# A change to a kernel

A Trainium2 kernel in Tile for eight cores. Each change is traced through the code before it is run; then its result is given, and at the end why.

## The inputs

From the reference program:

~~~python
kernel_name = 'mk_prb_d1_jaxref_r8_3ff0d7'
~~~

The reference program's inputs, by name, type and shape, before any split over the cores:

~~~text
L0_attn_x: bfloat16 [2, 1024, 128]
L0_attn_Wq: bfloat16 [128, 128]
L0_attn_bq: bfloat16 [128]
L0_attn_Wk: bfloat16 [128, 32]
L0_attn_bk: bfloat16 [32]
L0_attn_Wv: bfloat16 [128, 32]
L0_attn_bv: bfloat16 [32]
L0_attn_Wo: bfloat16 [128, 128]
L0_attn_bo: bfloat16 [128]
L0_ffn_Wg: bfloat16 [8, 128]
L0_ffn_W1: bfloat16 [8, 256, 128]
L0_ffn_b1: bfloat16 [8, 256]
L0_ffn_W2: bfloat16 [8, 256, 128]
L0_ffn_b2: bfloat16 [8, 256]
L0_ffn_W3: bfloat16 [8, 128, 256]
L0_ffn_b3: bfloat16 [8, 128]
~~~

## The kernel

This version passes the check below.

~~~python
import math
import numpy as np
import concourse.bass as bass
import concourse.tile as tile
from concourse import mybir
from concourse.libnrt import (
    PhysicalAddress,
    get_dma_mask_from_physical,
    logical_to_physical_core_id,
)
BF = mybir.dt.bfloat16
F32 = mybir.dt.float32
F16 = mybir.dt.float16
U32 = mybir.dt.uint32
AF = mybir.ActivationFunctionType
OP = mybir.AluOpType
EPS = 1e-5
BIG = -30000.0
def input_shard_spec():
    return {"L0_attn_x": ("core_a", None, None)}
def _bf(a):
    import ml_dtypes
    return np.ascontiguousarray(a).astype(ml_dtypes.bfloat16)
def _constants():
    ident = np.eye(128, dtype=np.float32)
    permq = np.zeros((128, 4, 4, 32), np.float32)
    permk = np.zeros((128, 4, 32), np.float32)
    for g in range(4):
        for d in range(8):
            for j in range(4):
                col = (4 * g + j) * 8
                for s, src in enumerate((d, d ^ 1, d, d ^ 1)):
                    permq[col + src, j, g, s * 8 + d] = 1.0
            for s, src in enumerate((d, d, d ^ 1, d ^ 1)):
                permk[g * 8 + src, g, s * 8 + d] = 1.0
    imask = np.zeros((4, 32, 4, 32), np.float32)
    for n in range(32):
        imask[:, n, :, n] = 1.0
    blob = np.concatenate(
        [
            ident,
            permq.reshape(128, 512),
            permk.reshape(128, 128),
            imask.reshape(128, 128),
            np.tile(np.arange(8, dtype=np.float32)[None], (128, 1)),
        ],
        axis=1,
    )
    maskt = np.zeros((4, 4, 32, 128), np.float32)
    for c in range(4):
        for n in range(32):
            for p in range(128):
                if p > 4 * n + c:
                    maskt[c, :, n, p] = BIG
    maskt = maskt.reshape(4, 128, 128)
    freq = np.exp(-(np.arange(0, 8, 2, dtype=np.float32) / 8) * np.log(np.float32(10000.0))).astype(np.float32)
    def tables(pos, kind):
        ang = pos[None, :].astype(np.float32) * freq[:, None]
        cos, sin = np.cos(ang), np.sin(ang)
        out = np.zeros((4, 4, 8, len(pos)), np.float32)
        for s in range(4):
            rot = (s % 2 == 1) if kind == "q" else (s >= 2)
            for d in range(8):
                if rot:
                    out[:, s, d] = (-sin if d % 2 == 0 else sin)[d // 2]
                else:
                    out[:, s, d] = cos[d // 2]
        return out.reshape(128, len(pos))
    csk = tables(np.arange(1024), "k").astype(np.float16)
    csq = np.stack([tables(np.arange(256) * 4 + c, "q") for c in range(4)]).astype(np.float16)
    return _bf(blob), _bf(maskt), csk, csq
def kernel(tc: tile.TileContext, ins: dict, outs: list) -> None:
    nc = tc.nc
    A = lambda k: ins["L0_attn_" + k]
    Fn = lambda k: ins["L0_ffn_" + k]
    out = outs[0]
    blob_d, maskt_d, csk_d, csq_d = [nc.inline_tensor(a, name=f"kc{i}") for i, a in enumerate(_constants())]
    SC = 1.0 / math.sqrt(8.0)
    ET = mybir.EngineType
    with (
        tc.sbuf_pool(name="c", bufs=1) as cp,
        tc.sbuf_pool(name="p", bufs=3) as pp,
        tc.psum_pool(name="sc", bufs=2) as scp,
        tc.psum_pool(name="v", bufs=2) as vp,
        tc.psum_pool(name="o", bufs=1) as op_,
        tc.psum_pool(name="y", bufs=1) as yp,
        tc.tile_pool(name="d", bufs=1, space=bass.MemoryType.DRAM) as dp,
    ):
        def T(shape, dt, name):
            return cp.tile(shape, dt, name=name)
        def S2(name, shape=(128, 2, 512), dt=F32):
            return scp.tile(list(shape), dt, name=name, tag="sc")
        def S1(name, shape=(128, 512), dt=F32):
            return vp.tile(list(shape), dt, name=name, tag="v")
        def mm(o, lhsT, rhs, start, stop):
            nc.tensor.matmul(o, lhsT, rhs, start=start, stop=stop, skip_group_check=True)
        xq = T([128, 2, 128], BF, "xq")
        xk = T([128, 2, 4, 128], BF, "xk")
        blob = T([128, 904], BF, "blob")
        maskt = T([128, 128], BF, "maskt")
        csk = T([128, 1024], F16, "csk")
        csq = T([128, 256], F16, "csq")
        vec = T([128, 128], BF, "vec")
        wq = T([128, 128], BF, "wq")
        wk = T([128, 32], BF, "wk")
        wv = T([128, 32], BF, "wv")
        wo = T([128, 128], BF, "wo")
        bcol = T([128, 2], BF, "bcol")
        rows = T([1, 160], BF, "rows")
        b3 = T([8, 128], BF, "b3")
        w1t = T([128, 1, 2048], BF, "w1t")
        w2t = T([128, 1, 2048], BF, "w2t")
        w3t = T([128, 2, 1024], BF, "w3t")
        wz = T([128, 512], BF, "wz")
        mhalf = T([128, 4], F32, "mhalf")
        ones = T([1, 128], BF, "ones")
        vaug = T([128, 8, 4, 9], BF, "vaug")
        gath = T([128, 2, 2, 512], BF, "gath")
        PD = {(i, gp): T([128, 8, 128], BF, f"PD{i}{gp}") for i in (1, 2, 3) for gp in range(2)}
        ident = blob[:, 0:128]
        permq = blob[:, 128:640]
        permk = blob[0:32, 640:768]
        imask = blob[:, 768:896]
        iota8 = blob[:, 896:904]
        with tc.manual_schedule(engines={ET.PE, ET.Activation, ET.DVE, ET.Pool, ET.SP}):
            nc.vector.memset(vec[:], 0.0)
            nc.vector.memset(wz[:], 0.0)
            nc.vector.memset(ones[:], 1.0)
            nc.vector.memset(mhalf[:], -0.5)
            c_ac = nc.scalar.partition_id() % 4
            x4 = A("x")[0].rearrange("(t p r) d -> p t (r d)", t=2, p=128, r=4)
            nc.scalar.dma_start(out=xq[:], in_=x4[:, :, bass.ds(c_ac * 128, 128)])
            nc.gpsimd.dma_start(out=blob[:], in_=blob_d[:, :])
            nc.sync.dma_start_transpose(out=w1t[:], in_=Fn("W1")[:, :, :].rearrange("e f h -> (e f) h"))
            nc.scalar.dma_start(out=wq[:], in_=A("Wq")[:, :])
            for t in range(2):
                nc.scalar.dma_start(out=xk[:, t].rearrange("p r d -> p (r d)"), in_=x4[:, t, :])
            nc.gpsimd.dma_start(out=vec[0:16, :], in_=Fn("b1")[:, :].rearrange("e (f p) -> (e f) p", p=128))
            nc.gpsimd.dma_start(out=wk[:], in_=A("Wk")[:, :])
            nc.gpsimd.dma_start(out=bcol[:, 0:1], in_=A("bq")[:].rearrange("(d o) -> d o", o=1))
            nc.scalar.dma_start(out=csq[:], in_=csq_d[bass.ds(c_ac, 1), :, :].rearrange("o p n -> p (o n)"))
            nc.gpsimd.dma_start(out=vec[32:40, :], in_=Fn("Wg")[:, :])
            nc.scalar.dma_start(out=csk[:], in_=csk_d[:, :])
            nc.gpsimd.dma_start(out=bcol[0:32, 1:2], in_=A("bk")[:].rearrange("(d o) -> d o", o=1))
            nc.scalar.dma_start(out=wv[:], in_=A("Wv")[:, :])
            nc.scalar.dma_start(out=maskt[:], in_=maskt_d[bass.ds(c_ac, 1), :, :].rearrange("o p n -> p (o n)"))
            nc.sync.dma_start_transpose(out=w2t[:], in_=Fn("W2")[:, :, :].rearrange("e f h -> (e f) h"))
            nc.sync.dma_start_transpose(out=w3t[:], in_=Fn("W3")[:, :, :].rearrange("e h f -> (e h) f"))
            nc.sync.dma_start(out=wo[:], in_=A("Wo")[:, :])
            nc.sync.dma_start(out=rows[:, 32:160], in_=A("bo")[:].rearrange("(o d) -> o d", o=1))
            nc.sync.dma_start(out=b3[:], in_=Fn("b3")[:, :])
            scr = T([1, 2], F32, "scr")
            nc.vector.memset(scr[:], 0.0)
            nc.scalar.activation(scr[:, 0:1], scr[:, 1:2], AF.Silu)
            warm = op_.tile([128, 512], F32, name="warm", tag="o")
            for i in range(9):
                mm(warm[:], wz[:, 0:128], wz[:], True, True)
            def ln_stats(x, n, name):
                st = T([128, n, 6], F32, name + "st")
                mv = T([128, n, 2], F32, name + "mv")
                rs = T([128, n], F32, name + "rs")
                for i in range(n):
                    nc.vector.bn_stats(st[:, i, :], x[:, i, :])
                for i in range(n):
                    nc.vector.bn_aggr(mv[:, i, :], st[:, i, :])
                ve = T([128, n], F32, name + "ve")
                nc.vector.tensor_scalar(ve[:], mv[:, :, 1], EPS, None, OP.add)
                nc.gpsimd.tensor_tensor(rs[:], ve[:], mhalf[:, 0:n], OP.pow)
                return mv, rs
            def ln_apply(dst, x, mv, rs, i):
                nc.vector.tensor_scalar(dst, x[:, i, :], mv[:, i, 0:1], rs[:, i : i + 1], OP.subtract, OP.mult)
            xqn = T([128, 2, 128], BF, "xqn")
            xqf = T([128, 2, 128], F32, "xqf")
            xql = T([128, 2, 128], BF, "xql")
            xkn = T([128, 2, 4, 128], BF, "xkn")
            qmv, qrs = ln_stats(xq, 2, "q")
            nc.gpsimd.dma_start(out=vec[16:32, :], in_=Fn("b2")[:, :].rearrange("e (f p) -> (e f) p", p=128))
            nc.gpsimd.dma_start(out=rows[:, 0:32], in_=A("bv")[:].rearrange("(o d) -> o d", o=1))
            pw = S1("pw", (128, 1024), BF)
            nc.tensor.transpose(pw[:, 0:128], wq[:], ident)
            nc.tensor.transpose(pw[0:32, 128:256], wk[:], ident)
            wT = T([128, 128], BF, "wT")
            wkT = T([32, 128], BF, "wkT")
            nc.scalar.copy(wT[:], pw[:, 0:128])
            nc.scalar.copy(wkT[:], pw[0:32, 128:256])
            pw2 = S2("pw2")
            mm(pw2[:, 0, :], wT[:], permq, True, True)
            mm(pw2[:, 1, 0:128], wkT[:], permk, True, True)
            wqA = T([128, 512], BF, "wqA")
            wkA = T([128, 128], BF, "wkA")
            nc.scalar.copy(wqA[:], pw2[:, 0, :])
            nc.scalar.copy(wkA[:], pw2[:, 1, 0:128])
            for t in range(2):
                ln_apply(xqn[:, t, :], xq, qmv, qrs, t)
            kmv0, krs0 = ln_stats(xk[:, 0], 4, "k0")
            pt = S1("pt", (128, 1024), BF)
            for t in range(2):
                nc.tensor.transpose(pt[:, t * 128 : t * 128 + 128], xqn[:, t, :], ident)
            xqT = T([128, 256], BF, "xqT")
            nc.scalar.copy(xqT[:], pt[:, 0:256])
            sT = T([128, 8, 512], BF, "sT")
            hT = T([128, 8, 512], BF, "hT")
            h2 = T([128, 8, 512], BF, "h2")
            def expert_mm(o, e, w, k):
                mm(o, vec[:], ident[:, 16 * k + 2 * e : 16 * k + 2 * e + 2].unsqueeze(2).broadcast_to([128, 2, 256]), True, False)
                for f in range(2):
                    mm(o[:, f * 256 : f * 256 + 256], w[:, 0, (2 * e + f) * 128 : (2 * e + f + 1) * 128], xqT[:], False, f == 1)
            def gate(i):
                g = S2("g")
                for k in range(2):
                    expert_mm(g[:, k, :], 2 * i + k, w1t, 0)
                nc.scalar.activation(sT[:, 2 * i : 2 * i + 2, :], g[:], AF.Silu)
            qA = T([128, 4, 256], BF, "qA")
            kA = T([128, 1024], BF, "kA")
            xkT = T([128, 1024], BF, "xkT")
            def q_proj(t):
                pq = S1("pq", (128, 4, 128))
                for j in range(4):
                    mm(pq[:, j, :], wqA[:, j * 128 : j * 128 + 128], xqT[:, t * 128 : t * 128 + 128], j == 0, False)
                for j in range(4):
                    mm(pq[:, j, :], permq[:, j * 128 : j * 128 + 128], bcol[:, 0:1].broadcast_to([128, 128]), False, j == 3)
                nc.vector.tensor_tensor(
                    qA[:, :, t * 128 : t * 128 + 128], pq[:],
                    csq[:, t * 128 : t * 128 + 128].unsqueeze(1).broadcast_to([128, 4, 128]), OP.mult,
                )
            def k_trans(t):
                pk = S1("pkt", (128, 4, 256), BF)
                for r in range(4):
                    nc.tensor.transpose(pk[:, r, 0:128], xkn[:, t, r, :], ident)
                nc.vector.tensor_copy(
                    xkT[:, t * 512 : t * 512 + 512].rearrange("p (n r) -> p r n", r=4), pk[:, :, 0:128]
                )
            def k_proj(t):
                pk = S1("pk")
                sl = slice(t * 512, t * 512 + 512)
                mm(pk[:], permk, bcol[0:32, 1:2].broadcast_to([32, 512]), True, False)
                mm(pk[:], wkA[:], xkT[:, sl], False, True)
                nc.vector.tensor_tensor(kA[:, sl], pk[:], csk[:, sl], OP.mult)
            def v_proj(t):
                pv = S1("pv", (128, 4, 4, 8))
                mm(pv[:], ones[:], rows[:, 0:32].unsqueeze(1).broadcast_to([1, 4, 32]), True, False)
                for i in range(4):
                    mm(pv[:, i, :, :], xkT[:, (4 * t + i) * 128 : (4 * t + i + 1) * 128], wv[:], False, i == 3)
                nc.vector.tensor_copy(vaug[:, 4 * t : 4 * t + 4, :, 0:8], pv[:])
            gate(0)
            q_proj(0)
            for i in range(4):
                ln_apply(xkn[:, 0, i, :], xk[:, 0], kmv0, krs0, i)
            gate(1)
            k_trans(0)
            k_proj(0)
            gate(2)
            v_proj(0)
            gate(3)
            q_proj(1)
            nc.vector.memset(vaug[:, :, :, 8:9], 1.0)
            for (i, gp), tl in PD.items():
                nc.gpsimd.memset(tl[:, :, 0 : 32 * i], 0.0)
            for t in range(2):
                ln_apply(xqf[:, t, :], xq, qmv, qrs, t)
            nc.gpsimd.tensor_tensor(xql[:], xqf[:], xqn[:], OP.subtract)
            gout = T([128, 16], F32, "gout")
            top = T([128, 2, 8], F32, "top")
            tix = T([128, 2, 8], U32, "tix")
            tif = T([128, 2, 2], F32, "tif")
            ex = T([128, 2], F32, "ex")
            df = T([128, 2], F32, "df")
            wts = T([128, 2, 2], F32, "wts")
            comb = T([128, 2, 8], F32, "comb")
            cmb2 = T([128, 2, 8], F32, "cmb2")
            combb = T([128, 16], BF, "combb")
            xqTl = T([128, 256], BF, "xqTl")
            wgT = T([128, 8], BF, "wgT")
            combT = T([8, 2, 128], BF, "combT")
            comb_d = dp.tile([8, 256], BF, name="comb_d")
            combB = T([128, 8, 256], BF, "combB")
            def route1():
                pl = S1("pl", (128, 1024), BF)
                for t in range(2):
                    nc.tensor.transpose(pl[:, t * 128 : t * 128 + 128], xql[:, t, :], ident)
                nc.tensor.transpose(pl[:, 256:264], vec[32:40, :], ident[32:40, 32:40])
                nc.vector.tensor_copy(xqTl[:], pl[:, 0:256])
                nc.vector.tensor_copy(wgT[:], pl[:, 256:264])
            def route2():
                pg = S1("pg")
                for t in range(2):
                    for k, xx in enumerate((xqT, xqTl)):
                        mm(pg[:, 8 * t : 8 * t + 8], xx[:, t * 128 : t * 128 + 128], wgT[:], t == 0 and k == 0, t == 1 and k == 1)
                nc.vector.tensor_copy(gout[:], pg[:, 0:16])
                for t in range(2):
                    nc.vector.max(top[:, t, :], gout[:, 8 * t : 8 * t + 8])
                    nc.vector.max_index(tix[:, t, :], top[:, t, :], gout[:, 8 * t : 8 * t + 8])
                nc.vector.tensor_copy(tif[:], tix[:, :, 0:2])
                nc.vector.tensor_tensor(df[:], top[:, :, 1], top[:, :, 0], OP.subtract)
                nc.scalar.activation(ex[:], df[:], AF.Exp)
            def route3():
                nc.vector.tensor_scalar(df[:], ex[:], 1.0, None, OP.add)
                nc.vector.reciprocal(wts[:, :, 0], df[:])
                nc.vector.tensor_tensor(wts[:, :, 1], wts[:, :, 0], ex[:], OP.mult)
                for t in range(2):
                    nc.vector.tensor_scalar(comb[:, t, :], iota8, tif[:, t, 0:1], wts[:, t, 0:1], OP.is_equal, OP.mult)
                    nc.vector.tensor_scalar(cmb2[:, t, :], iota8, tif[:, t, 1:2], wts[:, t, 1:2], OP.is_equal, OP.mult)
                nc.vector.tensor_tensor(combb[:].rearrange("p (t e) -> p t e", t=2), comb[:], cmb2[:], OP.add)
                pc = S1("pc", (8, 4, 256), BF)
                for t in range(2):
                    nc.tensor.transpose(pc[:, t, 0:128], combb[:, 8 * t : 8 * t + 8], ident)
                nc.vector.tensor_copy(combT[:], pc[:, 0:2, 0:128])
                nc.sync.dma_start(out=comb_d[:], in_=combT[:].rearrange("e t n -> e (t n)"))
                nc.sync.dma_start(out=combB[:].rearrange("p e n -> p (e n)"), in_=comb_d[:].rearrange("a b -> (a b)").partition_broadcast(128))
            def k_ln1():
                mv, rs = ln_stats(xk[:, 1], 4, "k1")
                for i in range(4):
                    ln_apply(xkn[:, 1, i, :], xk[:, 1], mv, rs, i)
            def value(e):
                v = S1("vv")
                expert_mm(v[:], e, w2t, 1)
                nc.vector.tensor_tensor(hT[:, e, :], v[:], sT[:, e, :], OP.mult)
                nc.gpsimd.tensor_tensor(
                    h2[:, e, :].rearrange("p (f n) -> p f n", f=2),
                    hT[:, e, :].rearrange("p (f n) -> p f n", f=2),
                    combB[:, e, :].unsqueeze(1).broadcast_to([128, 2, 256]),
                    OP.mult,
                )
            y = yp.tile([128, 2, 128], F32, name="y")
            def y_bias():
                for t in range(2):
                    mm(y[:, t, :], ones[:], rows[:, 32:160], t == 0, False)
                for t in range(2):
                    mm(y[:, t, :], combT[:, t, :], b3[:], False, False)
            def down(e):
                for f in range(2):
                    for t in range(2):
                        mm(y[:, t, :], h2[:, e, f * 256 + t * 128 : f * 256 + t * 128 + 128], w3t[:, f, e * 128 : e * 128 + 128], False, False)
            O = op_.tile([128, 2, 16, 9], F32, name="O", tag="o")
            at = T([128, 2, 16, 8], BF, "at")
            rc = T([128, 2, 16], F32, "rc")
            atT = T([128, 2, 128], BF, "atT")
            fin = T([128, 2, 128], BF, "fin")
            rounds = [(t, kb, gp) for t in range(2) for kb in range(4 * t + 4) for gp in range(2)]
            scores = {}
            def qk(i):
                t, kb, gp = rounds[i]
                d = kb - 4 * t
                q0 = max(0, 32 * d)
                s = S2("s", (128, 2, 4, 128))
                for gl in range(2):
                    r = 32 * (2 * gp + gl)
                    mm(s[:, gl, :, q0:], kA[r : r + 32, kb * 128 : kb * 128 + 128], qA[r : r + 32, :, t * 128 + q0 : t * 128 + 128], True, d < 0)
                if d >= 0:
                    for gl in range(2):
                        r = 32 * (2 * gp + gl)
                        mm(s[:, gl, :, q0 : q0 + 32], maskt[r : r + 32, :], imask[r : r + 32, :].rearrange("p (j n) -> p j n", j=4), False, True)
                scores[i] = s
            def exp_(i):
                t, kb, gp = rounds[i]
                d = kb - 4 * t
                q0 = max(0, 32 * d)
                P = PD[(d, gp)] if d >= 1 else pp.tile([128, 8, 128], BF, name="P", tag="P")
                nc.scalar.activation(P[:, :, q0:], scores.pop(i)[:].rearrange("p a b c -> p (a b) c")[:, :, q0:], AF.Exp, scale=SC)
                return P
            def pvm(i, P):
                t, kb, gp = rounds[i]
                for hl in range(8):
                    g = 2 * gp + hl // 4
                    mm(O[:, t, 8 * gp + hl, :], P[:, hl, :], vaug[:, kb, g, :], i == 0 and hl == 0, kb == 4 * t + 3)
            def norm(t):
                nc.vector.reciprocal(rc[:, t, :], O[:, t, :, 8])
                nc.vector.tensor_tensor(at[:, t], O[:, t, :, 0:8], rc[:, t, :].unsqueeze(2).broadcast_to([128, 16, 8]), OP.mult)
            def proj(t):
                pa = S1("pa", (128, 1024), BF)
                nc.tensor.transpose(pa[:, 0:128], at[:, t].rearrange("p h d -> p (h d)"), ident)
                nc.vector.tensor_copy(atT[:, t, :], pa[:, 0:128])
                mm(y[:, t, :], atT[:, t, :], wo[:], False, True)
                nc.vector.tensor_tensor(fin[:, t, :], y[:, t, :], xq[:, t, :], OP.add)
            extra = {
                0: [route1], 1: [route2], 2: [route3], 3: [k_ln1], 4: [lambda: k_trans(1)],
                5: [lambda: k_proj(1)], 6: [lambda: v_proj(1)],
                9: [lambda: value(0), y_bias], 10: [lambda: value(1)], 11: [lambda: value(2), lambda: norm(0)],
                12: [lambda: value(3)], 13: [lambda: value(4), lambda: down(0)], 14: [lambda: value(5), lambda: down(1)],
                15: [lambda: value(6), lambda: down(2)], 16: [lambda: value(7), lambda: down(3)], 18: [lambda: down(4)],
                20: [lambda: down(5)], 21: [lambda: down(6)], 22: [lambda: down(7)],
            }
            qk(0)
            qk(1)
            nr = len(rounds)
            for i in range(nr):
                P = exp_(i)
                if i + 2 < nr:
                    qk(i + 2)
                pvm(i, P)
                for fn in extra.get(i, ()):
                    fn()
            norm(1)
            for t in range(2):
                proj(t)
            nc.gpsimd.memset(gath[:], 0.0)
        with tc.collective(replica_groups=[list(range(8))], shared_outs=[gath[:]], sems=1) as cc:
            (recv,) = cc.sems
            for arm in tc.SwitchCoreId([mybir.EngineType.Pool], n=256):
                lg = arm.logical
                r0 = lg - lg % 8
                r = lg % 8
                node = arm.node_id_4
                phys = lambda k: logical_to_physical_core_id(k, node, trn_type="TRN2")
                p0 = PhysicalAddress.from_phys(phys(r0), node_id=node)
                for t in range(2):
                    cc.remote_dma(
                        gath[:, t, r // 4, (r % 4) * 128 : (r % 4) * 128 + 128], fin[:, t, :],
                        remote_sem=recv, pid=p0.pnc, routing_id=p0.rid,
                        dma_engine_mask=get_dma_mask_from_physical(arm.pa.phys, p0.phys),
                    )
                if r == 0:
                    n = sum(bin(get_dma_mask_from_physical(phys(r0 + k), p0.phys)).count("1") for k in range(8))
                    cc.wait_inc(recv, 2 * n, acquire=[gath[:]])
        for t in range(2):
            nc.sync.dma_start(
                out=out[:, 512 * t : 512 * t + 512, :].rearrange("b (p c) d -> p b (c d)", c=4),
                in_=gath[:, t, :, :],
            )
~~~

## The check

Each version is built for the chip and then run in the instruction-level simulator with its race detector on. The run must end, and the outputs must be finite and agree with the reference within bounds. A version can fail by a data race, a semaphore race, a deadlock, NaN or inf, wrong values, a read of memory that it has not written, or a refusal by the build. The simulator fills memory that was never written with NaN and refuses most reads of bytes that still belong to an earlier tile. Tile gives a tile its slot at its first write; tiles of one tag take their slots in the order in which the code first writes them, while other ready work may be reordered; a deadlock over slots is found when the kernel is built. The race detector takes semaphore waits and drains, with what follows from them, as order. Queue order serves between TensorE's matmuls and transposes, except in the row-tile case below; on another engine it does not order a compute instruction's write after an earlier compute instruction's read, whatever the distance. It also counts as data races, when nothing orders them, two engines on one PSUM bank and 32-partition quadrant, reads included; two matmuls from different row tiles of one tiling mode into one bank and quadrant; and two Pool instructions in which different Q7 cores both read or both write the same 16 partitions, the cores being counted from each operand's start partition. A wait on an engine's compute instruction covers its earlier compute instructions. Most reads of SBUF or PSUM bytes last written under another tensor's name are refused, padding included.

## Change 1, to the kernel above

~~~diff
--- before.py
+++ after.py
@@ -100,7 +100,8 @@
         maskt = T([128, 128], BF, "maskt")
         csk = T([128, 1024], F16, "csk")
         csq = T([128, 256], F16, "csq")
-        vec = T([128, 128], BF, "vec")
+        vec1 = T([128, 128], BF, "vec1")
+        b2r = T([16, 128], BF, "b2r")
         wq = T([128, 128], BF, "wq")
         wk = T([128, 32], BF, "wk")
         wv = T([128, 32], BF, "wv")
@@ -123,38 +124,46 @@
         imask = blob[:, 768:896]
         iota8 = blob[:, 896:904]
         with tc.manual_schedule(engines={ET.PE, ET.Activation, ET.DVE, ET.Pool, ET.SP}):
-            nc.vector.memset(vec[:], 0.0)
             nc.vector.memset(wz[:], 0.0)
+            nc.vector.memset(vec1[:], 0.0)
             nc.vector.memset(ones[:], 1.0)
             nc.vector.memset(mhalf[:], -0.5)
+            scr = T([1, 2], F32, "scr")
+            nc.vector.memset(scr[:], 0.0)
+            x4 = A("x")[0].rearrange("(t p r) d -> p t (r d)", t=2, p=128, r=4)
+            nc.sync.dma_start(out=blob[:], in_=blob_d[:, :])
             c_ac = nc.scalar.partition_id() % 4
-            x4 = A("x")[0].rearrange("(t p r) d -> p t (r d)", t=2, p=128, r=4)
             nc.scalar.dma_start(out=xq[:], in_=x4[:, :, bass.ds(c_ac * 128, 128)])
-            nc.gpsimd.dma_start(out=blob[:], in_=blob_d[:, :])
+            nc.sync.dma_start(out=xk[:, 0].rearrange("p r d -> p (r d)"), in_=x4[:, 0, :])
+            nc.gpsimd.dma_start(out=wk[:], in_=A("Wk")[:, :])
+            nc.scalar.dma_start(out=wq[:], in_=A("Wq")[:, :])
             nc.sync.dma_start_transpose(out=w1t[:], in_=Fn("W1")[:, :, :].rearrange("e f h -> (e f) h"))
-            nc.scalar.dma_start(out=wq[:], in_=A("Wq")[:, :])
-            for t in range(2):
-                nc.scalar.dma_start(out=xk[:, t].rearrange("p r d -> p (r d)"), in_=x4[:, t, :])
-            nc.gpsimd.dma_start(out=vec[0:16, :], in_=Fn("b1")[:, :].rearrange("e (f p) -> (e f) p", p=128))
-            nc.gpsimd.dma_start(out=wk[:], in_=A("Wk")[:, :])
+            nc.scalar.activation(scr[:, 0:1], scr[:, 1:2], AF.Silu)
+            nc.gpsimd.dma_start(out=vec1[0:16, :], in_=Fn("b1")[:, :].rearrange("e (f p) -> (e f) p", p=128))
+            nc.gpsimd.dma_start(out=vec1[32:40, :], in_=Fn("Wg")[:, :])
+            nc.scalar.dma_start(out=csq[:], in_=csq_d[bass.ds(c_ac, 1), :, :].rearrange("o p n -> p (o n)"))
+            nc.scalar.dma_start(out=xk[:, 1].rearrange("p r d -> p (r d)"), in_=x4[:, 1, :])
             nc.gpsimd.dma_start(out=bcol[:, 0:1], in_=A("bq")[:].rearrange("(d o) -> d o", o=1))
-            nc.scalar.dma_start(out=csq[:], in_=csq_d[bass.ds(c_ac, 1), :, :].rearrange("o p n -> p (o n)"))
-            nc.gpsimd.dma_start(out=vec[32:40, :], in_=Fn("Wg")[:, :])
+            nc.gpsimd.dma_start(out=bcol[0:32, 1:2], in_=A("bk")[:].rearrange("(d o) -> d o", o=1))
             nc.scalar.dma_start(out=csk[:], in_=csk_d[:, :])
-            nc.gpsimd.dma_start(out=bcol[0:32, 1:2], in_=A("bk")[:].rearrange("(d o) -> d o", o=1))
-            nc.scalar.dma_start(out=wv[:], in_=A("Wv")[:, :])
-            nc.scalar.dma_start(out=maskt[:], in_=maskt_d[bass.ds(c_ac, 1), :, :].rearrange("o p n -> p (o n)"))
+            nc.gpsimd.dma_start(out=wv[:], in_=A("Wv")[:, :])
+            nc.gpsimd.dma_start(out=b2r[:], in_=Fn("b2")[:, :].rearrange("e (f p) -> (e f) p", p=128))
             nc.sync.dma_start_transpose(out=w2t[:], in_=Fn("W2")[:, :, :].rearrange("e f h -> (e f) h"))
             nc.sync.dma_start_transpose(out=w3t[:], in_=Fn("W3")[:, :, :].rearrange("e h f -> (e h) f"))
+            c_sp = nc.sync.partition_id() % 4
+            nc.sync.dma_start(out=maskt[:], in_=maskt_d[bass.ds(c_sp, 1), :, :].rearrange("o p n -> p (o n)"))
             nc.sync.dma_start(out=wo[:], in_=A("Wo")[:, :])
             nc.sync.dma_start(out=rows[:, 32:160], in_=A("bo")[:].rearrange("(o d) -> o d", o=1))
             nc.sync.dma_start(out=b3[:], in_=Fn("b3")[:, :])
-            scr = T([1, 2], F32, "scr")
-            nc.vector.memset(scr[:], 0.0)
-            nc.scalar.activation(scr[:, 0:1], scr[:, 1:2], AF.Silu)
-            warm = op_.tile([128, 512], F32, name="warm", tag="o")
-            for i in range(9):
-                mm(warm[:], wz[:, 0:128], wz[:], True, True)
+            OB = op_.tile([128, 512], F32, name="OB")
+            y = yp.tile([128, 2, 128], F32, name="y")
+            def warm(n):
+                for _ in range(n):
+                    mm(OB[:], wz[:, 0:128], wz[:], True, True)
+            def fill(n):
+                for _ in range(n):
+                    mm(OB[:, 288:512], wz[:, 0:128], wz[:, 0:224], False, False)
+            warm(6)
             def ln_stats(x, n, name):
                 st = T([128, n, 6], F32, name + "st")
                 mv = T([128, n, 2], F32, name + "mv")
@@ -174,11 +183,12 @@
             xql = T([128, 2, 128], BF, "xql")
             xkn = T([128, 2, 4, 128], BF, "xkn")
             qmv, qrs = ln_stats(xq, 2, "q")
-            nc.gpsimd.dma_start(out=vec[16:32, :], in_=Fn("b2")[:, :].rearrange("e (f p) -> (e f) p", p=128))
             nc.gpsimd.dma_start(out=rows[:, 0:32], in_=A("bv")[:].rearrange("(o d) -> o d", o=1))
+            kmv0, krs0 = ln_stats(xk[:, 0], 4, "k0")
             pw = S1("pw", (128, 1024), BF)
             nc.tensor.transpose(pw[:, 0:128], wq[:], ident)
             nc.tensor.transpose(pw[0:32, 128:256], wk[:], ident)
+            warm(2)
             wT = T([128, 128], BF, "wT")
             wkT = T([32, 128], BF, "wkT")
             nc.scalar.copy(wT[:], pw[:, 0:128])
@@ -186,29 +196,31 @@
             pw2 = S2("pw2")
             mm(pw2[:, 0, :], wT[:], permq, True, True)
             mm(pw2[:, 1, 0:128], wkT[:], permk, True, True)
+            warm(4)
             wqA = T([128, 512], BF, "wqA")
             wkA = T([128, 128], BF, "wkA")
             nc.scalar.copy(wqA[:], pw2[:, 0, :])
             nc.scalar.copy(wkA[:], pw2[:, 1, 0:128])
             for t in range(2):
                 ln_apply(xqn[:, t, :], xq, qmv, qrs, t)
-            kmv0, krs0 = ln_stats(xk[:, 0], 4, "k0")
             pt = S1("pt", (128, 1024), BF)
             for t in range(2):
                 nc.tensor.transpose(pt[:, t * 128 : t * 128 + 128], xqn[:, t, :], ident)
+            warm(2)
             xqT = T([128, 256], BF, "xqT")
             nc.scalar.copy(xqT[:], pt[:, 0:256])
             sT = T([128, 8, 512], BF, "sT")
             hT = T([128, 8, 512], BF, "hT")
             h2 = T([128, 8, 512], BF, "h2")
-            def expert_mm(o, e, w, k):
-                mm(o, vec[:], ident[:, 16 * k + 2 * e : 16 * k + 2 * e + 2].unsqueeze(2).broadcast_to([128, 2, 256]), True, False)
+            def expert_mm(o, e, w, first):
                 for f in range(2):
-                    mm(o[:, f * 256 : f * 256 + 256], w[:, 0, (2 * e + f) * 128 : (2 * e + f + 1) * 128], xqT[:], False, f == 1)
+                    mm(o[:, f * 256 : f * 256 + 256], w[:, 0, (2 * e + f) * 128 : (2 * e + f + 1) * 128], xqT[:], first and f == 0, f == 1)
             def gate(i):
                 g = S2("g")
                 for k in range(2):
-                    expert_mm(g[:, k, :], 2 * i + k, w1t, 0)
+                    e = 2 * i + k
+                    mm(g[:, k, :], vec1[:], ident[:, 2 * e : 2 * e + 2].unsqueeze(2).broadcast_to([128, 2, 256]), True, False)
+                    expert_mm(g[:, k, :], e, w1t, False)
                 nc.scalar.activation(sT[:, 2 * i : 2 * i + 2, :], g[:], AF.Silu)
             qA = T([128, 4, 256], BF, "qA")
             kA = T([128, 1024], BF, "kA")
@@ -242,23 +254,23 @@
                 for i in range(4):
                     mm(pv[:, i, :, :], xkT[:, (4 * t + i) * 128 : (4 * t + i + 1) * 128], wv[:], False, i == 3)
                 nc.vector.tensor_copy(vaug[:, 4 * t : 4 * t + 4, :, 0:8], pv[:])
-            gate(0)
-            q_proj(0)
             for i in range(4):
                 ln_apply(xkn[:, 0, i, :], xk[:, 0], kmv0, krs0, i)
+            for t in range(2):
+                ln_apply(xqf[:, t, :], xq, qmv, qrs, t)
+            nc.gpsimd.tensor_tensor(xql[:], xqf[:], xqn[:], OP.subtract)
+            gate(0)
             gate(1)
             k_trans(0)
+            gate(2)
+            q_proj(0)
             k_proj(0)
-            gate(2)
+            gate(3)
             v_proj(0)
-            gate(3)
-            q_proj(1)
             nc.vector.memset(vaug[:, :, :, 8:9], 1.0)
             for (i, gp), tl in PD.items():
                 nc.gpsimd.memset(tl[:, :, 0 : 32 * i], 0.0)
-            for t in range(2):
-                ln_apply(xqf[:, t, :], xq, qmv, qrs, t)
-            nc.gpsimd.tensor_tensor(xql[:], xqf[:], xqn[:], OP.subtract)
+            q_proj(1)
             gout = T([128, 16], F32, "gout")
             top = T([128, 2, 8], F32, "top")
             tix = T([128, 2, 8], U32, "tix")
@@ -271,6 +283,7 @@
             combb = T([128, 16], BF, "combb")
             xqTl = T([128, 256], BF, "xqTl")
             wgT = T([128, 8], BF, "wgT")
+            b2T = T([128, 16], F32, "b2T")
             combT = T([8, 2, 128], BF, "combT")
             comb_d = dp.tile([8, 256], BF, name="comb_d")
             combB = T([128, 8, 256], BF, "combB")
@@ -278,9 +291,11 @@
                 pl = S1("pl", (128, 1024), BF)
                 for t in range(2):
                     nc.tensor.transpose(pl[:, t * 128 : t * 128 + 128], xql[:, t, :], ident)
-                nc.tensor.transpose(pl[:, 256:264], vec[32:40, :], ident[32:40, 32:40])
+                nc.tensor.transpose(pl[:, 256:264], vec1[32:40, :], ident[32:40, 32:40])
+                nc.tensor.transpose(pl[:, 264:280], b2r[:], ident[0:16, 0:16])
                 nc.vector.tensor_copy(xqTl[:], pl[:, 0:256])
                 nc.vector.tensor_copy(wgT[:], pl[:, 256:264])
+                nc.vector.tensor_copy(b2T[:], pl[:, 264:280])
             def route2():
                 pg = S1("pg")
                 for t in range(2):
@@ -313,15 +328,16 @@
                     ln_apply(xkn[:, 1, i, :], xk[:, 1], mv, rs, i)
             def value(e):
                 v = S1("vv")
-                expert_mm(v[:], e, w2t, 1)
-                nc.vector.tensor_tensor(hT[:, e, :], v[:], sT[:, e, :], OP.mult)
+                expert_mm(v[:], e, w2t, True)
+                for f in range(2):
+                    fs = slice(f * 256, f * 256 + 256)
+                    nc.vector.scalar_tensor_tensor(hT[:, e, fs], v[:, fs], b2T[:, 2 * e + f : 2 * e + f + 1], sT[:, e, fs], OP.add, OP.mult)
                 nc.gpsimd.tensor_tensor(
                     h2[:, e, :].rearrange("p (f n) -> p f n", f=2),
                     hT[:, e, :].rearrange("p (f n) -> p f n", f=2),
                     combB[:, e, :].unsqueeze(1).broadcast_to([128, 2, 256]),
                     OP.mult,
                 )
-            y = yp.tile([128, 2, 128], F32, name="y")
             def y_bias():
                 for t in range(2):
                     mm(y[:, t, :], ones[:], rows[:, 32:160], t == 0, False)
@@ -331,12 +347,15 @@
                 for f in range(2):
                     for t in range(2):
                         mm(y[:, t, :], h2[:, e, f * 256 + t * 128 : f * 256 + t * 128 + 128], w3t[:, f, e * 128 : e * 128 + 128], False, False)
-            O = op_.tile([128, 2, 16, 9], F32, name="O", tag="o")
+            O = OB[:, 0:288].rearrange("p (t h d) -> p t h d", t=2, h=16)
             at = T([128, 2, 16, 8], BF, "at")
             rc = T([128, 2, 16], F32, "rc")
             atT = T([128, 2, 128], BF, "atT")
             fin = T([128, 2, 128], BF, "fin")
-            rounds = [(t, kb, gp) for t in range(2) for kb in range(4 * t + 4) for gp in range(2)]
+            rounds = [(0, 0, 0), (0, 0, 1), (0, 1, 0), (0, 1, 1)]
+            rounds += [(1, 0, 0), (0, 2, 0), (1, 0, 1), (0, 2, 1), (1, 1, 0), (0, 3, 0), (1, 1, 1), (0, 3, 1)]
+            rounds += [(1, 2, 0), (1, 2, 1), (1, 3, 0), (1, 5, 0), (1, 3, 1), (1, 5, 1), (1, 4, 0), (1, 6, 0)]
+            rounds += [(1, 4, 1), (1, 6, 1), (1, 7, 0), (1, 7, 1)]
             scores = {}
             def qk(i):
                 t, kb, gp = rounds[i]
@@ -362,7 +381,7 @@
                 t, kb, gp = rounds[i]
                 for hl in range(8):
                     g = 2 * gp + hl // 4
-                    mm(O[:, t, 8 * gp + hl, :], P[:, hl, :], vaug[:, kb, g, :], i == 0 and hl == 0, kb == 4 * t + 3)
+                    mm(O[:, t, 8 * gp + hl, :], P[:, hl, :], vaug[:, kb, g, :], i == 0 and hl == 0, kb == 7)
             def norm(t):
                 nc.vector.reciprocal(rc[:, t, :], O[:, t, :, 8])
                 nc.vector.tensor_tensor(at[:, t], O[:, t, :, 0:8], rc[:, t, :].unsqueeze(2).broadcast_to([128, 16, 8]), OP.mult)
@@ -372,14 +391,16 @@
                 nc.vector.tensor_copy(atT[:, t, :], pa[:, 0:128])
                 mm(y[:, t, :], atT[:, t, :], wo[:], False, True)
                 nc.vector.tensor_tensor(fin[:, t, :], y[:, t, :], xq[:, t, :], OP.add)
+            V = lambda e: (lambda: value(e))
+            D = lambda e: (lambda: down(e))
+            F = lambda n: (lambda: fill(n))
             extra = {
-                0: [route1], 1: [route2], 2: [route3], 3: [k_ln1], 4: [lambda: k_trans(1)],
-                5: [lambda: k_proj(1)], 6: [lambda: v_proj(1)],
-                9: [lambda: value(0), y_bias], 10: [lambda: value(1)], 11: [lambda: value(2), lambda: norm(0)],
-                12: [lambda: value(3)], 13: [lambda: value(4), lambda: down(0)], 14: [lambda: value(5), lambda: down(1)],
-                15: [lambda: value(6), lambda: down(2)], 16: [lambda: value(7), lambda: down(3)], 18: [lambda: down(4)],
-                20: [lambda: down(5)], 21: [lambda: down(6)], 22: [lambda: down(7)],
+                0: [route2, F(2)], 1: [route3, F(2)], 2: [k_ln1, F(2)], 3: [lambda: k_trans(1), F(2)],
+                4: [lambda: k_proj(1)], 5: [lambda: v_proj(1)], 6: [V(0), y_bias], 7: [V(1)],
+                8: [V(2)], 9: [V(3)], 10: [V(4), D(0)], 11: [V(5), D(1)], 12: [V(6), D(2)], 13: [V(7), D(3)],
+                14: [D(4), lambda: norm(0)], 15: [F(2)], 16: [D(5)], 17: [F(2)], 18: [D(6)], 19: [F(2)], 20: [D(7)], 21: [F(2)],
             }
+            route1()
             qk(0)
             qk(1)
             nr = len(rounds)
~~~

### Trace

1. The hunks in order:
 - `vec` becomes `vec1` (128x128 bf16) plus `b2r` (16x128 bf16).
 - The loads are reordered over the SP, ACT and Pool queues. `maskt` moves to SP with `c_sp`, and `wv` to Pool.
 - `warm` becomes tile `OB` (pool "o", one bank), with helpers `warm(n)` and `fill(n)`. `y` is created earlier.
 - `kmv0` statistics move up, and `warm` calls are added in the projections.
 - `expert_mm` loses its bias matmul. `gate` keeps it with `vec1`.
 - The prologue is reordered, with `xql` earlier and `q_proj(1)` later.
 - New `b2T` [128,16] fp32. `route1` gains a transpose of `b2r` into `pl[:, 264:280]` and a copy.
 - `value` uses two `scalar_tensor_tensor` instructions.
 - `O` becomes a view of `OB[:, 0:288]`, `rounds` a hand-made list, and the stop flag `kb == 7`.
 - `extra` is rewritten, and `route1()` runs before `qk(0)`.

2. Loads. Are all bytes of `vec1` and `b2r` written before use? `nc.vector.memset(vec1[:], 0.0)` covers all 128 rows, then DMAs fill rows 0:16 and 32:40. `b2r[:]` gets 16 rows from `b2` viewed as (e f) = 16 by 128. `wv`, `maskt` and `xk` halves each have one full load written ahead of their readers, and Tile tracks those dependencies. `c_sp` is taken on SP and used in an SP DMA. `scr` is memset before the Silu that reads it. No unwritten read arises here.

3. PSUM space: "sc" 2 x 2 banks, "v" 2, "o" 1, "y" 1, in all 8. `OB` is 512 fp32 = one 2 KiB bank, and `O` takes 2*16*9 = 288 columns of it. `fill` writes 288:512, which is 224 columns, matching `wz[:, 0:224]`. The space fits exactly as before.

4. Does `fill` or `warm` disturb the attention sums? Warm runs end before round 0. In `pvm`, `i == 0 and hl == 0` is the only start, which clears the whole bank's bits. Later matmuls overwrite first and then add. `fill` passes start False on other columns and adds zeros. `fill` and `pvm` both have K = 128, so queue order between them holds. The sums stay intact.

5. Rounds. Indices 0–3 are t=0 with kb 0,1. Indices 4–11 alternate t=1 kb 0,1 with t=0 kb 2,3. Indices 12–23 are t=1 kb 2,2,3,5,3,5,4,6,4,6,7,7. That is 8 for t=0 and 16 for t=1, each (t,kb,gp) once. The first kb >= 4 is round 15, whose `qk(15)` is issued at i=13. `k_ln1`, `k_trans(1)`, `k_proj(1)` and `v_proj(1)` sit at 2–5. `norm(0)` at 14 follows the last t=0 round, 11. PD tiles: t=0 uses d=1 at rounds 2,3 and t=1 at 15,17; the zeros in columns below 32*d are never overwritten. Order and coverage hold.

6. Does the missing stop for t=0 matter when `norm(0)` reads `O[:, 0]`? The Trainium skill's PSUM page states that `last_mm` has no observable effect and that a synchronised mid-group read is allowed. `mm` also passes `skip_group_check=True`. The DVE read against later PE writes is in one tile, so Tile serializes the bank. That question is answered by those rules.

7. `value`: `expert_mm(v[:], e, w2t, True)` starts at f=0 and clears the bank; f=1 goes to columns 256:512 with clear bits and overwrites. The bias column `2 * e + f` matches the (e f) rows of `b2r` once transposed. The operands are PSUM `v`, an SBUF fp32 [128,1] scalar and SBUF `sT`: one PSUM tensor input, legal on VectorE. In `gate`, column selectors 2e, 2e+1 pick rows 0..15 of `vec1`, correct for b1.

8. `route1`, by PE instruction into `pl` (1024 bf16 = one bank):
 - two transposes of `xql[:, t, :]`, K = 128, columns 0:256;
 - `nc.tensor.transpose(pl[:, 256:264], vec1[32:40, :], ident[32:40, 32:40])`, K = 8 starting at partition 32, hence the 32-row tile at row 32;
 - `nc.tensor.transpose(pl[:, 264:280], b2r[:], ident[0:16, 0:16])`, K = 16 starting at partition 0, hence the 32-row tile at row 0.
 Both small ones write output partitions 0–127, so all four quadrants of one bank. Are they in different row tiles of one tiling mode? Yes: both are 32 rows by 128 columns, at rows 32 and 0. In the version before, only the vec transpose was a 32-row one there; its neighbours were K = 128, another mode.

9. Does anything order those two transposes? Both are TensorE writes of one tile on disjoint columns. `b2r` gives the second a wait on a Pool DMA, not on the first transpose. The DVE copies follow both. No other engine's access of `pl` lies between them. The skill's tensor engine page lets matmuls in distinct row groups run concurrently, and its PSUM page says different row tiles may not access one bank at the same time, software having to synchronise; two such writes were measured to raise a collision. Tile gives two TensorE instructions queue order only, which does not serve across row tiles. The separate columns do not help, since the rule is by bank and quadrant. This is a conflict at `pl`, on every core.

10. Other neighbouring row-tile pairs. `y_bias` has K = 1 and K = 8, both at row 0: the same tile. In `qk`, gl 0 and 1 have rows 32*(2gp) and 32*(2gp)+32, but each `s[:, gl]` is its own bank, and `exp_` reads before the slot returns. `k_proj` mixes K = 32 and K = 128, two modes. No second pair appears.

11. Slot order of tag "v" in the prologue: `pw`, `pt`, `pkt`, `pq`, `pk`, `pv`, `pq`, `pl`. Each is released by a copy or multiply issued right after its writers, so no cycle shows. Pool instructions (`xql`, the PD memsets) all start at partition 0, so cores keep to their own 16 partitions.

12. Weighing: operands, coverage and values hold on the printed lines. The one fault is the pair of 32-row transposes in `route1`, back to back into one bank from row tiles 32 and 0. It needs no special timing to be unordered, and it comes before any output. The forecast is a data race reported on `pl`.

Verdict before the run: it fails with a data race (chance of passing: 6 in 100).

### Result

The version failed with a data race.

~~~text
concourse.bass_interp.WorkerRaceCondition: Worker process crashed during simulation: 1 (exit code 1), 2 (exit code 1), 3 (exit code 1), 4 (exit code 1), 5 (exit code 1), 6 (exit code 1), 7 (exit code 1), 8 (exit code 1)
Worker 1 raised bass_rust.PsumBankConflict: PSUM bank conflict (core 0): PE WRITE(pl_352) and the earlier PE WRITE(pl_352) both use PSUM bank 5, partitions 0-31, and nothing orders them: the earlier instruction is PE instruction #148 and engine PE is only synchronized with PE instructions through #126. PSUM collision: two Tensor Engine matmuls from different row tiles (stationary operands at SBUF partitions 32 and 0, tiling mode 32x128) write the same PSUM bank quadrant (partitions 0-127 and 0-127) without ordering. The PE array runs different row tiles of one tiling mode concurrently; on trn2 [cut]
Prior Instruction I-355 :  PE Matmult out=[dt.bfloat16@pl_352_set+256:[[1024, 128], [1, 8]]] in=[dt.bfloat16@blob_116_set+28960:[[904, 8], [1, 8]], dt.bfloat16@vec1_120_set+4096:[[128, 8], [1, 128]]] start_tensor_calc=True stop_tensor_calc=True is_transpose=True tile_size=(32, 128) tile_position=(32, 0) ldweights=False  layer=timed_kernel
Current Instruction I-356 :  PE Matmult out=[dt.bfloat16@pl_352_set+264:[[1024, 128], [1, 16]]] in=[dt.bfloat16@blob_116_set:[[904, 16], [1, 16]], dt.bfloat16@b2r_121_set:[[128, 16], [1, 128]]] start_tensor_calc=True stop_tensor_calc=True is_transpose=True tile_size=(32, 128) tile_position=(0, 0) ldweights=False  update:S[PE_88]+=4 layer=timed_kernel
Prior Instruction Traceback:
File "kernel.py", line 403, in kernel
route1()
File "kernel.py", line 294, in route1
nc.tensor.transpose(pl[:, 256:264], vec1[32:40, :], ident[32:40, 32:40])
~~~

## Trying a fix

Step 9 found this fault. I-355 is the `vec1[32:40, :]` transpose, tile_position (32, 0); I-356 is the `b2r[:]` one at (0, 0). Both have tile_size (32, 128) and write `pl_352` in bank 5, unordered. The repair must put both stationary operands in one row tile.

~~~diff
--- before.py
+++ after.py
@@ -102,5 +102,5 @@
         csq = T([128, 256], F16, "csq")
         vec1 = T([128, 128], BF, "vec1")
-        b2r = T([16, 128], BF, "b2r")
+        b2r = T([48, 128], BF, "b2r")
         wq = T([128, 128], BF, "wq")
         wk = T([128, 32], BF, "wk")
@@ -148,5 +148,5 @@
             nc.scalar.dma_start(out=csk[:], in_=csk_d[:, :])
             nc.gpsimd.dma_start(out=wv[:], in_=A("Wv")[:, :])
-            nc.gpsimd.dma_start(out=b2r[:], in_=Fn("b2")[:, :].rearrange("e (f p) -> (e f) p", p=128))
+            nc.gpsimd.dma_start(out=b2r[32:48, :], in_=Fn("b2")[:, :].rearrange("e (f p) -> (e f) p", p=128))
             nc.sync.dma_start_transpose(out=w2t[:], in_=Fn("W2")[:, :, :].rearrange("e f h -> (e f) h"))
             nc.sync.dma_start_transpose(out=w3t[:], in_=Fn("W3")[:, :, :].rearrange("e h f -> (e h) f"))
@@ -293,5 +293,5 @@
                     nc.tensor.transpose(pl[:, t * 128 : t * 128 + 128], xql[:, t, :], ident)
                 nc.tensor.transpose(pl[:, 256:264], vec1[32:40, :], ident[32:40, 32:40])
-                nc.tensor.transpose(pl[:, 264:280], b2r[:], ident[0:16, 0:16])
+                nc.tensor.transpose(pl[:, 264:280], b2r[32:48, :], ident[32:48, 32:48])
                 nc.vector.tensor_copy(xqTl[:], pl[:, 0:256])
                 nc.vector.tensor_copy(wgT[:], pl[:, 256:264])
~~~

Both small transposes now start at partition 32, so they share a row tile and queue order serves. Rows 32:48 of `b2r` are the only ones loaded and the only ones read, and `ident[32:48, 32:48]` is a 16 by 16 identity, so `b2T` keeps its values. The tile still takes 128 bf16 per partition. The remaining risk is a later fault that the first hid, in the reordered rounds; slot reuse across row tiles there passes through the exp reads. Chance of passing: 87 in 100.

The patched version passed the check.

The run confirms that the check accepts both small transposes in one row tile; the patched version was not run on a chip. The patch cures the fault: queue order serves within a row tile, so no wait is added. One row tile is not the only repair, though the text before the run says that it must be: a wait between the two writes, or a different PSUM bank for one of them, would also meet the rule. It gives up no part of the change; only the rows of `b2r` that hold `b2` move. The printed lines show no other place to mend. The pass covers all hunks together and proves none of them alone.

## Why change 1 failed

The deciding rule stands in the check and the message: different row tiles of one tiling mode run concurrently, and queue order does not serve across them. The Trainium skill's PSUM page leaves the synchronisation of such writes to software.

In the passing kernel the `vec[32:40, :]` transpose was the only 32-row one in `pl`; its neighbours in that tile had K = 128.

A chip is at risk too: for two TensorE writes from different row tiles of one mode into one bank and quadrant, that page reports error 1004 at four or more fp32 columns per matmul and silently wrong sums at one or two. This kernel was not run on a chip.

The trace in hindsight. The forecast before the first run was right, by the real cause. Steps 8 and 9 decided it, and both hold. The pass of the patched version, which keeps the `rounds`, the `O` view of `OB`, the `fill` calls and the `value` code, settles for the check the doubts of steps 4 to 7 and 11. Step 10 named no second pair, and the patched version's pass shows none.

To carry over. When a change adds a transpose or matmul that uses only a row tile of the array (32 or 64 rows) beside another such one in the same PSUM bank, compare their operands' start partitions. If the row tiles differ within one tiling mode, queue order and disjoint columns do not make a shared bank and quadrant safe; one row tile, another bank or a wait between the two does.
